# A change to a kernel

A Trainium2 kernel in Tile for eight cores. Each change is traced through the code before it is run; then its result is given, and at the end why.

## The inputs

From the reference program:

~~~python
kernel_name = 'mk_adj_preln_d2_adj_r2_659172'
_drawn_inputs = setup_float32
def setup_float32(seed: int=0):
    np.random.seed(seed)
    _w = jnp.asarray
    def _rec_inputs():
        import jax
        import jax.numpy as jnp
        _gk = jax.random.key(0)
        x = -0.0005207 + 1.001 * jax.random.normal(jax.random.fold_in(_gk, 1), (8192, 128), jnp.float32)
        _a = jax.random.bernoulli(jax.random.fold_in(_gk, 2), 0.00195312, (8192, 8192))
        _a = jnp.logical_or(_a, jnp.swapaxes(_a, -1, -2))
        _a = jnp.logical_or(_a, jnp.eye(8192, dtype=bool))
        _af = _a.astype(jnp.float32)
        adj = _af
        return (x, adj)
    x, adj = _rec_inputs()
    def _L0_gnn_setup():
        import jax, jax.numpy as jnp
        import numpy as np
        N = 4096
        D = 128
        ALPHA = 0.2
        NEG_INF = -9000000000000000.0
        key = jax.random.key(0)
        k1, k2, k3, k4, k5, k6 = jax.random.split(key, 6)
        inputs = jax.random.normal(k1, (N, D), dtype=jnp.float32)
        adj = (jax.random.uniform(k2, (N, N)) < 32.0 / N).astype(jnp.float32)
        adj = jnp.maximum(adj, jnp.eye(N, dtype=jnp.float32))
        cmt_weight = jax.random.uniform(k3, (N, 1), dtype=jnp.float32)
        W = jax.random.normal(k4, (D, D), dtype=jnp.float32) * (1.0 / np.sqrt(D))
        a1 = jax.random.normal(k5, (D, 1), dtype=jnp.float32) * 0.1
        a2 = jax.random.normal(k6, (D, 1), dtype=jnp.float32) * 0.1
        return {'inputs': inputs, 'adj': adj, 'cmt_weight': cmt_weight, 'W': W, 'a1': a1, 'a2': a2}
    _L0_gnn_all = _L0_gnn_setup()
    _L0_gnn_in = {k: v for k, v in _L0_gnn_all.items() if k in ('cmt_weight', 'W', 'a1', 'a2')}
    del _L0_gnn_all
    def _L1_gnn_setup():
        import jax, jax.numpy as jnp
        import numpy as np
        N = 10000
        D = 128
        F = 128
        K = F // 8
        key = jax.random.key(0)
        k1, k2, k3, k4, k5 = jax.random.split(key, 5)
        h = jax.random.normal(k1, (N, D), dtype=jnp.float32)
        adj = jax.random.uniform(k2, (N, N), dtype=jnp.float32)
        W1 = jax.random.normal(k3, (D, K), dtype=jnp.float32) * 0.05
        W2 = jax.random.normal(k4, (K, D, F), dtype=jnp.float32) * 0.05
        b = jax.random.normal(k5, (K, F), dtype=jnp.float32) * 0.05
        return {'h': h, 'adj': adj, 'W1': W1, 'W2': W2, 'b': b}
    _L1_gnn_all = _L1_gnn_setup()
    _L1_gnn_in = {k: v for k, v in _L1_gnn_all.items() if k in ('W1', 'W2', 'b')}
    del _L1_gnn_all
    return {'x': x, 'adj': adj, 'L0_gnn_cmt_weight': _L0_gnn_in['cmt_weight'], 'L0_gnn_W': _L0_gnn_in['W'], 'L0_gnn_a1': _L0_gnn_in['a1'], 'L0_gnn_a2': _L0_gnn_in['a2'], 'L1_gnn_W1': _L1_gnn_in['W1'], 'L1_gnn_W2': _L1_gnn_in['W2'], 'L1_gnn_b': _L1_gnn_in['b']}
def setup_float32(seed=0):
    import zlib
    import numpy as np
    out = dict(_drawn_inputs(seed))
    spreads = {}
    factors = {'L0_gnn_a1': 6.427, 'L1_gnn_b': 6.357}
    for name, (base, spread) in spreads.items():
        noise = np.random.default_rng([zlib.crc32(name.encode()), seed]).standard_normal(out[name].shape)
        drawn = base * np.exp(spread * noise) if base else spread * noise
        out[name] = jnp.asarray(drawn.astype(out[name].dtype))
    for name, factor in factors.items():
        out[name] = (out[name] * factor).astype(out[name].dtype)
    return out
def setup_inputs():
    return {k: jnp.asarray(v).astype(jnp.bfloat16) for k, v in setup_float32(0).items()}
~~~

## The kernel

This version passes the check below.

~~~python
from contextlib import ExitStack
from concourse import mybir
from concourse.masks import make_identity
BF = mybir.dt.bfloat16
F32 = mybir.dt.float32
A = mybir.AluOpType
AF = mybir.ActivationFunctionType
GROUPS = [list(range(8))]
R = 1024
D = 128
K = 16
NA = 6
NB = 2
WA = NA * 128
WB = NB * 128
EPS = 1e-5
TINY = 1e-32
SHIFT = 24.0
BIG = 2.0 ** 126
def input_shard_spec():
    rows = ("core_a", "core_b", "hbm")
    return {"x": (rows, None), "adj": (rows, None)}
def kernel(tc, ins, outs):
    nc = tc.nc
    x, adj, out = ins["x"], ins["adj"], outs[0]
    W, a1, a2 = ins["L0_gnn_W"], ins["L0_gnn_a1"], ins["L0_gnn_a2"]
    W1, W2, b = ins["L1_gnn_W1"], ins["L1_gnn_W2"], ins["L1_gnn_b"]
    unitsA = [(r, th * 4 + j) for th in range(2) for r in range(8) for j in range(4)]
    unitsB = [(r, jts) for r in range(8) for jts in ((0, 1, 2, 3), (4, 5, 6, 7))]
    NUA, NUB = len(unitsA), len(unitsB)
    with ExitStack() as st:
        st.enter_context(tc.manual_schedule())
        cp = st.enter_context(tc.sbuf_pool(name="const", bufs=1))
        wp = st.enter_context(tc.sbuf_pool(name="work", bufs=2))
        natp = st.enter_context(tc.sbuf_pool(name="nat", bufs=1))
        adjp = st.enter_context(tc.sbuf_pool(name="adjt", bufs=1))
        ep = st.enter_context(tc.sbuf_pool(name="ew", bufs=1))
        tp_ = st.enter_context(tc.psum_pool(name="tps", bufs=5))
        accp = st.enter_context(tc.psum_pool(name="accps", bufs=1))
        NNAT = 5
        NQ = 64
        nat = {}
        def load(q):
            th, r, Tq = q // 32, (q // 4) % 8, q % 4
            t = natp.tile([128, 2, 512], BF, name=f"nat{q}", offset=(q % NNAT) * 2048)
            j0 = r * R + th * 512
            nc.sync.dma_start(out=t[:], in_=adj[Tq * 256:(Tq + 1) * 256, j0:j0 + 512].rearrange("(p s) j -> p s j", s=2))
            nat[q] = t
        xs = cp.tile([128, 8, D], BF, name="xs", tag="xs")
        xr = x[:, :].rearrange("(T p s) d -> p T s d", p=128, s=2)
        for g in range(2):
            nc.sync.dma_start(out=xs[:, 4 * g:4 * g + 4, :].rearrange("p (T s) d -> p T s d", s=2), in_=xr[:, 2 * g:2 * g + 2])
        Wext = cp.tile([128, 128], BF, name="Wext")
        nc.scalar.dma_start(out=Wext[:], in_=W[:, :])
        a12 = cp.tile([128, 2], BF, name="a12")
        nc.scalar.dma_start(out=a12[:, 1:2], in_=a2[:, :])
        nc.scalar.dma_start(out=a12[:, 0:1], in_=a1[:, :])
        nc.scalar.preload_act_table_set("natural_log_exp_and_others")
        for q in range(NNAT):
            load(q)
        ident = cp.tile([128, 128], BF, name="ident")
        make_identity(nc, ident[:])
        W1s = cp.tile([128, K], BF, name="W1s")
        nc.gpsimd.dma_start(out=W1s[:], in_=W1[:, :])
        W2s = cp.tile([128, K, 128], BF, name="W2s")
        nc.gpsimd.dma_start(out=W2s[:], in_=W2[:, :, :].rearrange("k c f -> c k f"))
        bs = cp.tile([K, 128], BF, name="bs")
        nc.gpsimd.dma_start(out=bs[:], in_=b[:, :])
        eps_t = cp.tile([128, 1], F32, name="eps_t")
        nc.vector.memset(eps_t[:], EPS)
        sh_t = cp.tile([128, 1], F32, name="sh_t")
        nc.vector.memset(sh_t[:], -SHIFT)
        tiny = cp.tile([128, 128], BF, name="tiny")
        nc.vector.memset(tiny[:], TINY)
        mine = cp.tile([128, 9, 130], BF, name="mine", tag="m1")
        nc.vector.memset(mine[:, 8, 128:130], 8.0)
        Wp = cp.tile([128, 8, 9, 130], BF, name="Wp", tag="gather")
        XpA = [cp.tile([128, 8, 3, 128], BF, name=f"XpA{g}") for g in range(2)]
        c1 = tc.collective(replica_groups=GROUPS, shared_outs=[Wp[:], XpA[0][:], XpA[1][:]], sems=4)
        cc1 = c1.__enter__()
        adjT = {}
        msk = {}
        Pt = {}
        def T(q):
            th, r, Tq = q // 32, (q // 4) % 8, q % 4
            if Tq == 0:
                adjT[r, th] = adjp.tile([128, 4, R], BF, name=f"aT{q}")
            ps = tp_.tile([128, 4, 256], BF, name="pT", tag="t")
            for j in range(4):
                for i in range(2):
                    c = (j // 2) * 256 + j % 2
                    nc.tensor.transpose(ps[:, j, i * 128:(i + 1) * 128], nat[q][:, i, c:c + 255:2], ident[:])
            nc.scalar.copy(adjT[r, th][:, :, Tq * 256:(Tq + 1) * 256], ps[:])
            if q + NNAT < NQ:
                load(q + NNAT)
        def aT(r, jt, lo, hi):
            return adjT[r, jt // 4][:, jt % 4, lo:hi]
        def tile_of(u):
            if u < NUA:
                r, jt = unitsA[u]
                return r, (jt,), 0, WA
            r, jts = unitsB[u - NUA]
            return r, jts, WA, WB
        def mask_src(u):
            r, jts, lo, w = tile_of(u)
            return adjT[r, jts[0] // 4][:, jts[0] % 4:jts[0] % 4 + len(jts), lo:lo + w]
        def view(t, u):
            r, jts, lo, w = tile_of(u)
            return t[:, 0:len(jts) * w].rearrange("p (a b) -> p a b", b=w)
        def M_act(u):
            m = ep.tile([128, 1024], BF, name="msk", tag="m", bufs=3)
            nc.scalar.activation(view(m, u), mask_src(u), AF.Relu, scale=BIG)
            msk[u] = m
        def XMP(u, act_m, pool_p):
            r, jts, lo, w = tile_of(u)
            P = ep.tile([128, 1024], BF, name="P", tag="P", bufs=5)
            for n, jt in enumerate(jts):
                nc.vector.tensor_scalar(P[:, n * w:(n + 1) * w], Rb[:, lo:lo + w], Wp[:, r, jt, 129:130], None, op0=A.max)
            if not act_m:
                m = ep.tile([128, 1024], BF, name="msk", tag="m", bufs=3)
                nc.vector.tensor_scalar(view(m, u), mask_src(u), 0.0, None, op0=A.is_gt)
                msk[u] = m
            nw = len(jts) * w
            eng = nc.gpsimd if pool_p else nc.vector
            eng.tensor_tensor(P[:, 0:nw], P[:, 0:nw], msk[u][:, 0:nw], op=A.min if act_m else A.mult)
            Pt[u] = P
        accA = [accp.tile([128, 3, 129], F32, name=f"acc0_{g}", tag=f"a{g}") for g in range(2)]
        accB = accp.tile([128, 2, 129], F32, name="acc0_2", tag="b")
        def acc0(ib):
            return accA[ib // 3][:, ib % 3, :] if ib < NA else accB[:, ib - NA, :]
        def MM(u):
            r, jts, lo, w = tile_of(u)
            for n, jt in enumerate(jts):
                for i in range(w // 128):
                    ib = lo // 128 + i
                    nc.tensor.matmul(acc0(ib), Pt[u][:, n * w + i * 128:n * w + (i + 1) * 128], Wp[:, r, jt, 0:129],
                                     start=(u in (0, NUA) and n == 0 and ib in (0, 3, 6)), stop=False, skip_group_check=True)
        def ln_stats(src, nt):
            stats = wp.tile([128, nt, 6], F32, name="stats", tag="st")
            mv = wp.tile([128, nt, 2], F32, name="mv", tag="mv")
            rstd = wp.tile([128, nt], F32, name="rstd", tag="rs")
            for t in range(nt):
                nc.vector.bn_stats(stats[:, t, :], src(t))
            for t in range(nt):
                nc.vector.bn_aggr(mv[:, t, :], stats[:, t, :])
            nc.scalar.activation(rstd[:], mv[:, :, 1], AF.Ln, bias=eps_t[:, 0:1])
            nc.scalar.activation(rstd[:], rstd[:], AF.Exp, scale=-0.5)
            return mv, rstd
        def ln_norm(src, nt, mv, rstd):
            hn = wp.tile([128, nt, D], BF, name="hn", tag="hn") if nt == 4 else natp.tile([128, nt, D], BF, name=f"hn{nt}", offset=7168)
            for t in range(nt):
                nc.vector.tensor_scalar(hn[:, t, :], src(t), mv[:, t, 0:1], rstd[:, t:t + 1], op0=A.subtract, op1=A.mult)
            return hn
        def ln_T(hn, nt, dst):
            ps = tp_.tile([128, nt * 128], BF, name="ph", tag="t")
            for t in range(nt):
                nc.tensor.transpose(ps[:, t * 128:(t + 1) * 128], hn[:, t, :], ident[:])
            nc.scalar.activation(dst, ps[:], AF.Relu)
        hT = wp.tile([128, R], BF, name="hT", tag="hT", bufs=1)
        vq = cp.tile([128, 8], F32, name="vq")
        def proj(g):
            ps = tp_.tile([128, 4, 128], F32, name="pwh", tag="t")
            pf = tp_.tile([128, 4], F32, name="pf", tag="t")
            for t in range(4):
                nc.tensor.matmul(pf[:, t:t + 1], hT[:, (4 * g + t) * 128:(4 * g + t + 1) * 128], w2c[:], start=(t == 0), stop=(t == 3), skip_group_check=True)
            for t in range(4):
                nc.tensor.matmul(ps[:, t, :], hT[:, (4 * g + t) * 128:(4 * g + t + 1) * 128], Wext[:], start=(t == 0), stop=(t == 3), skip_group_check=True)
            nc.scalar.activation(vq[:, 4 * g:4 * g + 4], pf[:], AF.Exp, scale=0.2)
            nc.scalar.activation(mine[:, 4 * g:4 * g + 4, 129:130].rearrange("p a b -> p (a b)"), pf[:], AF.Exp, scale=0.8, bias=sh_t[:, 0:1])
            nc.vector.tensor_tensor(mine[:, 4 * g:4 * g + 4, 0:128], ps[:], vq[:, 4 * g:4 * g + 4].unsqueeze(2).to_broadcast([128, 4, 128]), op=A.mult)
            nc.vector.tensor_copy(mine[:, 4 * g:4 * g + 4, 128:129].rearrange("p a b -> p (a b)"), vq[:, 4 * g:4 * g + 4])
        def bcast(cc, sem, dst, src):
            return cc.remote_dma_broadcast_einops(dst, src, remote_sem=sem, repeat="R p t f -> S p R t f")
        s0 = lambda t: xs[:, t, :]
        s1 = lambda t: xs[:, 4 + t, :]
        mv0, rs0 = ln_stats(s0, 4)
        psw = tp_.tile([128, 128], BF, name="psw", tag="t")
        nc.tensor.transpose(psw[:], Wext[:], ident[:])
        WT = cp.tile([128, 128], BF, name="WT")
        nc.vector.tensor_copy(WT[:], psw[:])
        T(0)
        hn0 = ln_norm(s0, 4, mv0, rs0)
        mv1, rs1 = ln_stats(s1, 4)
        psa = tp_.tile([128, 2], F32, name="psa", tag="t")
        nc.tensor.matmul(psa[:], WT[:], a12[:], start=True, stop=True)
        ln_T(hn0, 4, hT[:, 0:512])
        w2c = cp.tile([128, 1], BF, name="w2c")
        nc.vector.tensor_copy(w2c[:], psa[:, 1:2])
        w1bc = cp.tile([128, 128], BF, name="w1bc")
        nc.vector.tensor_copy(w1bc[:], psa[:, 0:1].to_broadcast([128, 128]))
        hn1 = ln_norm(s1, 4, mv1, rs1)
        proj(0)
        inc0 = bcast(cc1, cc1.sems[0], Wp[:, :, 0:4, :], mine[:, 0:4, :])
        T(1)
        ln_T(hn1, 4, hT[:, 512:1024])
        proj(1)
        pse = tp_.tile([128, 128], F32, name="pse", tag="t")
        for t in range(8):
            nc.tensor.matmul(pse[:], hT[:, t * 128:(t + 1) * 128], Wext[:], start=(t == 0), stop=(t == 7))
        nc.vector.tensor_copy(mine[:, 8, 0:128], pse[:])
        inc1 = bcast(cc1, cc1.sems[1], Wp[:, :, 4:9, :], mine[:, 4:9, :])
        Rb = cp.tile([128, R], BF, name="Rb")
        for g in range(2):
            ps = tp_.tile([128, 512], F32, name="pr", tag="t")
            nc.tensor.matmul(ps[:], w1bc[:], hT[:, g * 512:(g + 1) * 512], start=True, stop=True)
            nc.scalar.activation(Rb[:, g * 512:(g + 1) * 512], ps[:], AF.Exp, scale=-0.8, bias=sh_t[:, 0:1])
            nc.vector.tensor_scalar(Rb[:, g * 512:(g + 1) * 512], Rb[:, g * 512:(g + 1) * 512], 1.0, None, op0=A.min)
        cc1.wait_inc(cc1.sems[0], inc0, acquire=[Wp[:, :, 0:4, :]])
        cc1.wait_inc(cc1.sems[1], inc1, acquire=[Wp[:, :, 4:9, :]])
        esum = cp.tile([128, 129], BF, name="esum")
        x1h = {}
        def x1(ib):
            return x1h["t"][:, ib, :]
        nodeT = {}
        GOFF = 4096
        def fin_items(h, tiles, subs, send):
            nt = len(tiles)
            t0 = tiles[0]
            rec = wp.tile([128, nt], F32, name="rec", tag="rec")
            xv = lambda t: x1(t0 + t)
            stt = {}
            def f0():
                for ib in tiles:
                    nc.tensor.matmul(acc0(ib), tiny[:], esum[:], start=False, stop=True, skip_group_check=True)
                for n, ib in enumerate(tiles):
                    nc.vector.reciprocal(rec[:, n:n + 1], acc0(ib)[:, 128:129])
                for n, ib in enumerate(tiles):
                    nc.scalar.activation(x1(ib), acc0(ib)[:, 0:128], AF.Relu, scale=rec[:, n:n + 1])
            def f1():
                v = x1h["t"][:, t0:t0 + nt, :]
                nc.vector.tensor_tensor(v, v, xs[:, t0:t0 + nt, :], op=A.add)
                stt["mv"], stt["rs"] = ln_stats(xv, nt)
            def f2():
                hn = ln_norm(xv, nt, stt["mv"], stt["rs"])
                h2T = wp.tile([128, nt * 128], BF, name="h2T", tag="hT", bufs=1)
                ln_T(hn, nt, h2T[:])
                stt["h2T"] = h2T
            def sub(n, ts):
                w = len(ts) * 128
                o = (ts[0] - t0) * 128
                hv = lambda: stt["h2T"][:, o:o + w]
                Gs = {}
                def f3():
                    ps = tp_.tile([K, w], F32, name="pn", tag="t")
                    nc.tensor.matmul(ps[:], W1s[:], hv(), start=True, stop=True)
                    nT = cp.tile([K, w], BF, name=f"nodeT{ts[0]}")
                    nc.scalar.copy(nT[:], ps[:])
                    for i, ib in enumerate(ts):
                        nodeT[ib] = nT[:, i * 128:(i + 1) * 128]
                    stt["px", n] = accp.tile([128, len(ts), 128], F32, name=f"px{h}{n}", tag=f"a{n}" if h == 0 else "b")
                def bc(k):
                    pb = tp_.tile([128, w], F32, name="pb", tag="t")
                    nc.tensor.matmul(pb[:], W1s[:, k:k + 1].to_broadcast([128, 128]), hv(), start=True, stop=True)
                    G = natp.tile([128, w], BF, name=f"G{h}{n}{k}", offset=GOFF + ((h + n) * K + k) % 4 * 768)
                    if h == 0 or k % 2:
                        nc.scalar.copy(G[:], pb[:])
                        nc.vector.tensor_tensor(G[:], G[:], hv(), op=A.mult)
                    else:
                        nc.vector.tensor_tensor(G[:], pb[:], hv(), op=A.mult)
                    Gs[k] = G
                def gm(k):
                    for i in range(len(ts)):
                        nc.tensor.matmul(stt["px", n][:, i, :], Gs[k][:, i * 128:(i + 1) * 128], W2s[:, k, :],
                                         start=(k == 0 and i == 0), stop=(k == K - 1), skip_group_check=True)
                def wk(k):
                    def f():
                        if k < K:
                            bc(k)
                        if k >= 2:
                            gm(k - 2)
                    return f
                def f4():
                    mx = natp.tile([128, len(ts), 128], BF, name=f"mx{h}{n}", offset=8704 + (h + n) % 2 * 768)
                    nc.scalar.copy(mx[:], stt["px", n][:])
                    send(n, mx)
                return [f3] + [wk(k) for k in range(K + 2)] + [f4]
            items = [f0, f1, f2]
            for n, ts in enumerate(subs):
                items += sub(n, ts)
            return items
        Xp = {}
        acc1 = []
        def l1_items(ts, src):
            items = []
            for ib in range(8):
                for r in range(8):
                    def f(ib=ib, r=r):
                        if not acc1:
                            acc1.extend(accp.tile([128, 4, 128], F32, name=f"acc1_{g}", tag=f"a{g}") for g in range(2))
                        for i, jt in enumerate(ts):
                            nc.tensor.matmul(acc1[ib // 4][:, ib % 4, :], aT(r, jt, ib * 128, (ib + 1) * 128), src()[:, r, i, :],
                                             start=(jt == 0 and r == 0 and ib % 4 == 0), stop=False, skip_group_check=True)
                    items.append(f)
            return items
        sends = {}
        def sendA(n, mx):
            sends[n] = bcast(cc1, cc1.sems[2 + n], XpA[n][:], mx[:])
        NU = NUA + NUB
        kinds, mm_at = {}, {}
        for u in range(NU):
            if u < NUA:
                act_m, pool_p = False, u % 2 == 1 and u < NUA - 2
            else:
                pool_p = (u - NUA) % 2 == 1 and u < NU - 2
                act_m = not pool_p
            kinds[u] = (act_m, pool_p)
            mm_at.setdefault(u + (3 if pool_p else 1), []).append(u)
        nT = 2
        AHEAD = 8
        while nT < AHEAD:
            T(nT)
            nT += 1
        finq, l1q = [], []
        doneA = 0
        for s in range(NU + 4):
            while nT < min(NQ, s + AHEAD + 1):
                T(nT)
                nT += 1
            if s + 1 < NU and kinds[s + 1][0]:
                M_act(s + 1)
            if s < NU:
                XMP(s, *kinds[s])
            if s == 2:
                with nc.allow_low_precision(reason="uniform weights of rows with no neighbour"):
                    nc.vector.tensor_reduce(esum[:], Wp[:, :, 8, 0:129].rearrange("p r f -> p f r"), axis=mybir.AxisListType.X, op=A.add)
            for m in mm_at.get(s, []):
                MM(m)
                doneA += m < NUA
                if doneA == NUA and m < NUA:
                    x1h["t"] = cp.tile([128, 8, D], F32, name="x1", tag="m1")
                    finq = fin_items(0, list(range(6)), [[0, 1, 2], [3, 4, 5]], sendA)
                    finq.pop(0)()
            if s > NUA:
                for _ in range(4 if s > NUA + 3 else 1):
                    if finq:
                        finq.pop(0)()
            if s == NUA + 12:
                cc1.wait_inc(cc1.sems[2], sends[0], acquire=[XpA[0][:]])
                l1q = l1_items([0, 1, 2], lambda: XpA[0])
            if s >= NUA + 12:
                for _ in range(4):
                    if l1q:
                        l1q.pop(0)()
        while finq:
            finq.pop(0)()
        cc1.wait_inc(cc1.sems[3], sends[1], acquire=[XpA[1][:]])
        c1.__exit__(None, None, None)
        XpB = natp.tile([128, 8, 2, 128], BF, name="XpB", offset=0)
        og = cp.tile([128, 8, 8, D], BF, name="og", tag="gather")
        c2 = tc.collective(replica_groups=GROUPS, shared_outs=[XpB[:], og[:]], sems=5)
        cc2 = c2.__enter__()
        def sendB(n, mx):
            sends[2] = bcast(cc2, cc2.sems[0], XpB[:], mx[:])
        l1q += l1_items([3, 4, 5], lambda: XpA[1])
        finq = fin_items(1, [6, 7], [[6, 7]], sendB)
        plan = [0, 8, 8, 4] + [2] * 18 + [0]
        for n, f in zip(plan, finq):
            f()
            for _ in range(n):
                if l1q:
                    l1q.pop(0)()
        for f in l1q:
            f()
        cc2.wait_inc(cc2.sems[0], sends[2], acquire=[XpB[:]])
        l1q = l1_items([6, 7], lambda: XpB)
        mo = cp.tile([128, 8, D], BF, name="mo", tag="xs")
        for pc in range(4):
            for ib in (2 * pc, 2 * pc + 1):
                nc.tensor.matmul(acc1[ib // 4][:, ib % 4, :], nodeT[ib], bs[:], start=False, stop=False, skip_group_check=True)
                for _ in range(8):
                    l1q.pop(0)()
            lo = (2 * pc) % 4
            nc.vector.scalar_tensor_tensor(mo[:, 2 * pc:2 * pc + 2, :], acc1[pc // 2][:, lo:lo + 2, :], 0.0, x1h["t"][:, 2 * pc:2 * pc + 2, :], op0=A.max, op1=A.add)
            inc = bcast(cc2, cc2.sems[1 + pc], og[:, :, 2 * pc:2 * pc + 2, :], mo[:, 2 * pc:2 * pc + 2, :])
            cc2.wait_inc(cc2.sems[1 + pc], inc, acquire=[og[:, :, 2 * pc:2 * pc + 2, :]])
        c2.__exit__(None, None, None)
        for pc in range(4):
            o = out[:, :].rearrange("(r T p s) d -> T p r (s d)", r=8, p=128, s=2)[pc]
            for g, eng in enumerate((nc.sync, nc.scalar)):
                eng.dma_start(out=o[:, 4 * g:4 * g + 4, :], in_=og[:, 4 * g:4 * g + 4, 2 * pc:2 * pc + 2, :].rearrange("p r s d -> p r (s d)"))
~~~

## The check

Each version is built for the chip and then run in the instruction-level simulator with its race detector on. The run must end, and the outputs must be finite and agree with the reference within bounds. A version can fail by a data race, a semaphore race, a deadlock, NaN or inf, wrong values, a read of memory that it has not written, or a refusal by the build. The simulator fills memory that was never written with NaN and refuses most reads of bytes that still belong to an earlier tile. Tile gives a tile its slot at its first write; tiles of one tag take their slots in the order in which the code first writes them, while other ready work may be reordered; a deadlock over slots is found when the kernel is built.

## Change 1, to the kernel above

~~~diff
--- before.py
+++ after.py
@@ -9,10 +9,6 @@
 R = 1024
 D = 128
 K = 16
-NA = 6
-NB = 2
-WA = NA * 128
-WB = NB * 128
 EPS = 1e-5
 TINY = 1e-32
 SHIFT = 24.0
@@ -25,24 +21,23 @@
     x, adj, out = ins["x"], ins["adj"], outs[0]
     W, a1, a2 = ins["L0_gnn_W"], ins["L0_gnn_a1"], ins["L0_gnn_a2"]
     W1, W2, b = ins["L1_gnn_W1"], ins["L1_gnn_W2"], ins["L1_gnn_b"]
-    unitsA = [(r, th * 4 + j) for th in range(2) for r in range(8) for j in range(4)]
-    unitsB = [(r, jts) for r in range(8) for jts in ((0, 1, 2, 3), (4, 5, 6, 7))]
-    NUA, NUB = len(unitsA), len(unitsB)
+    units = [(r, th * 4 + j) for th in range(2) for r in range(8) for j in range(4)]
+    NU = len(units)
     with ExitStack() as st:
         st.enter_context(tc.manual_schedule())
         cp = st.enter_context(tc.sbuf_pool(name="const", bufs=1))
         wp = st.enter_context(tc.sbuf_pool(name="work", bufs=2))
-        natp = st.enter_context(tc.sbuf_pool(name="nat", bufs=1))
+        sc = st.enter_context(tc.sbuf_pool(name="scratch", bufs=1))
         adjp = st.enter_context(tc.sbuf_pool(name="adjt", bufs=1))
-        ep = st.enter_context(tc.sbuf_pool(name="ew", bufs=1))
-        tp_ = st.enter_context(tc.psum_pool(name="tps", bufs=5))
+        tp_ = st.enter_context(tc.psum_pool(name="tps", bufs=4))
         accp = st.enter_context(tc.psum_pool(name="accps", bufs=1))
-        NNAT = 5
+        NNAT, NP, NM = 5, 5, 4
+        POFF, MOFF = NNAT * 2048, (NNAT + NP) * 2048
         NQ = 64
         nat = {}
         def load(q):
             th, r, Tq = q // 32, (q // 4) % 8, q % 4
-            t = natp.tile([128, 2, 512], BF, name=f"nat{q}", offset=(q % NNAT) * 2048)
+            t = sc.tile([128, 2, 512], BF, name=f"nat{q}", offset=(q % NNAT) * 2048)
             j0 = r * R + th * 512
             nc.sync.dma_start(out=t[:], in_=adj[Tq * 256:(Tq + 1) * 256, j0:j0 + 512].rearrange("(p s) j -> p s j", s=2))
             nat[q] = t
@@ -75,8 +70,7 @@
         mine = cp.tile([128, 9, 130], BF, name="mine", tag="m1")
         nc.vector.memset(mine[:, 8, 128:130], 8.0)
         Wp = cp.tile([128, 8, 9, 130], BF, name="Wp", tag="gather")
-        XpA = [cp.tile([128, 8, 3, 128], BF, name=f"XpA{g}") for g in range(2)]
-        c1 = tc.collective(replica_groups=GROUPS, shared_outs=[Wp[:], XpA[0][:], XpA[1][:]], sems=4)
+        c1 = tc.collective(replica_groups=GROUPS, shared_outs=[Wp[:]], sems=2)
         cc1 = c1.__enter__()
         adjT = {}
         msk = {}
@@ -95,46 +89,31 @@
                 load(q + NNAT)
         def aT(r, jt, lo, hi):
             return adjT[r, jt // 4][:, jt % 4, lo:hi]
-        def tile_of(u):
-            if u < NUA:
-                r, jt = unitsA[u]
-                return r, (jt,), 0, WA
-            r, jts = unitsB[u - NUA]
-            return r, jts, WA, WB
         def mask_src(u):
-            r, jts, lo, w = tile_of(u)
-            return adjT[r, jts[0] // 4][:, jts[0] % 4:jts[0] % 4 + len(jts), lo:lo + w]
-        def view(t, u):
-            r, jts, lo, w = tile_of(u)
-            return t[:, 0:len(jts) * w].rearrange("p (a b) -> p a b", b=w)
+            r, jt = units[u]
+            return adjT[r, jt // 4][:, jt % 4, :]
+        def mask_buf(u):
+            msk[u] = sc.tile([128, R], BF, name=f"msk{u}", offset=MOFF + (u % NM) * 2048)
+            return msk[u]
         def M_act(u):
-            m = ep.tile([128, 1024], BF, name="msk", tag="m", bufs=3)
-            nc.scalar.activation(view(m, u), mask_src(u), AF.Relu, scale=BIG)
-            msk[u] = m
+            nc.scalar.activation(mask_buf(u)[:], mask_src(u), AF.Relu, scale=BIG)
         def XMP(u, act_m, pool_p):
-            r, jts, lo, w = tile_of(u)
-            P = ep.tile([128, 1024], BF, name="P", tag="P", bufs=5)
-            for n, jt in enumerate(jts):
-                nc.vector.tensor_scalar(P[:, n * w:(n + 1) * w], Rb[:, lo:lo + w], Wp[:, r, jt, 129:130], None, op0=A.max)
+            r, jt = units[u]
+            P = sc.tile([128, R], BF, name=f"P{u}", offset=POFF + (u % NP) * 2048)
+            nc.vector.tensor_scalar(P[:], Rb[:], Wp[:, r, jt, 129:130], None, op0=A.max)
             if not act_m:
-                m = ep.tile([128, 1024], BF, name="msk", tag="m", bufs=3)
-                nc.vector.tensor_scalar(view(m, u), mask_src(u), 0.0, None, op0=A.is_gt)
-                msk[u] = m
-            nw = len(jts) * w
+                nc.vector.tensor_scalar(mask_buf(u)[:], mask_src(u), 0.0, None, op0=A.is_gt)
             eng = nc.gpsimd if pool_p else nc.vector
-            eng.tensor_tensor(P[:, 0:nw], P[:, 0:nw], msk[u][:, 0:nw], op=A.min if act_m else A.mult)
+            eng.tensor_tensor(P[:], P[:], msk[u][:], op=A.min if act_m else A.mult)
             Pt[u] = P
-        accA = [accp.tile([128, 3, 129], F32, name=f"acc0_{g}", tag=f"a{g}") for g in range(2)]
-        accB = accp.tile([128, 2, 129], F32, name="acc0_2", tag="b")
+        accs = [accp.tile([128, 3 if g < 2 else 2, 129], F32, name=f"acc0_{g}", tag=f"a{g}") for g in range(3)]
         def acc0(ib):
-            return accA[ib // 3][:, ib % 3, :] if ib < NA else accB[:, ib - NA, :]
+            return accs[ib // 3][:, ib % 3, :]
         def MM(u):
-            r, jts, lo, w = tile_of(u)
-            for n, jt in enumerate(jts):
-                for i in range(w // 128):
-                    ib = lo // 128 + i
-                    nc.tensor.matmul(acc0(ib), Pt[u][:, n * w + i * 128:n * w + (i + 1) * 128], Wp[:, r, jt, 0:129],
-                                     start=(u in (0, NUA) and n == 0 and ib in (0, 3, 6)), stop=False, skip_group_check=True)
+            r, jt = units[u]
+            for ib in range(8):
+                nc.tensor.matmul(acc0(ib), Pt[u][:, ib * 128:(ib + 1) * 128], Wp[:, r, jt, 0:129],
+                                 start=(u == 0 and ib % 3 == 0), stop=False, skip_group_check=True)
         def ln_stats(src, nt):
             stats = wp.tile([128, nt, 6], F32, name="stats", tag="st")
             mv = wp.tile([128, nt, 2], F32, name="mv", tag="mv")
@@ -147,7 +126,7 @@
             nc.scalar.activation(rstd[:], rstd[:], AF.Exp, scale=-0.5)
             return mv, rstd
         def ln_norm(src, nt, mv, rstd):
-            hn = wp.tile([128, nt, D], BF, name="hn", tag="hn") if nt == 4 else natp.tile([128, nt, D], BF, name=f"hn{nt}", offset=7168)
+            hn = wp.tile([128, nt, D], BF, name="hn", tag="hn")
             for t in range(nt):
                 nc.vector.tensor_scalar(hn[:, t, :], src(t), mv[:, t, 0:1], rstd[:, t:t + 1], op0=A.subtract, op1=A.mult)
             return hn
@@ -208,101 +187,11 @@
         cc1.wait_inc(cc1.sems[0], inc0, acquire=[Wp[:, :, 0:4, :]])
         cc1.wait_inc(cc1.sems[1], inc1, acquire=[Wp[:, :, 4:9, :]])
         esum = cp.tile([128, 129], BF, name="esum")
-        x1h = {}
-        def x1(ib):
-            return x1h["t"][:, ib, :]
-        nodeT = {}
-        GOFF = 4096
-        def fin_items(h, tiles, subs, send):
-            nt = len(tiles)
-            t0 = tiles[0]
-            rec = wp.tile([128, nt], F32, name="rec", tag="rec")
-            xv = lambda t: x1(t0 + t)
-            stt = {}
-            def f0():
-                for ib in tiles:
-                    nc.tensor.matmul(acc0(ib), tiny[:], esum[:], start=False, stop=True, skip_group_check=True)
-                for n, ib in enumerate(tiles):
-                    nc.vector.reciprocal(rec[:, n:n + 1], acc0(ib)[:, 128:129])
-                for n, ib in enumerate(tiles):
-                    nc.scalar.activation(x1(ib), acc0(ib)[:, 0:128], AF.Relu, scale=rec[:, n:n + 1])
-            def f1():
-                v = x1h["t"][:, t0:t0 + nt, :]
-                nc.vector.tensor_tensor(v, v, xs[:, t0:t0 + nt, :], op=A.add)
-                stt["mv"], stt["rs"] = ln_stats(xv, nt)
-            def f2():
-                hn = ln_norm(xv, nt, stt["mv"], stt["rs"])
-                h2T = wp.tile([128, nt * 128], BF, name="h2T", tag="hT", bufs=1)
-                ln_T(hn, nt, h2T[:])
-                stt["h2T"] = h2T
-            def sub(n, ts):
-                w = len(ts) * 128
-                o = (ts[0] - t0) * 128
-                hv = lambda: stt["h2T"][:, o:o + w]
-                Gs = {}
-                def f3():
-                    ps = tp_.tile([K, w], F32, name="pn", tag="t")
-                    nc.tensor.matmul(ps[:], W1s[:], hv(), start=True, stop=True)
-                    nT = cp.tile([K, w], BF, name=f"nodeT{ts[0]}")
-                    nc.scalar.copy(nT[:], ps[:])
-                    for i, ib in enumerate(ts):
-                        nodeT[ib] = nT[:, i * 128:(i + 1) * 128]
-                    stt["px", n] = accp.tile([128, len(ts), 128], F32, name=f"px{h}{n}", tag=f"a{n}" if h == 0 else "b")
-                def bc(k):
-                    pb = tp_.tile([128, w], F32, name="pb", tag="t")
-                    nc.tensor.matmul(pb[:], W1s[:, k:k + 1].to_broadcast([128, 128]), hv(), start=True, stop=True)
-                    G = natp.tile([128, w], BF, name=f"G{h}{n}{k}", offset=GOFF + ((h + n) * K + k) % 4 * 768)
-                    if h == 0 or k % 2:
-                        nc.scalar.copy(G[:], pb[:])
-                        nc.vector.tensor_tensor(G[:], G[:], hv(), op=A.mult)
-                    else:
-                        nc.vector.tensor_tensor(G[:], pb[:], hv(), op=A.mult)
-                    Gs[k] = G
-                def gm(k):
-                    for i in range(len(ts)):
-                        nc.tensor.matmul(stt["px", n][:, i, :], Gs[k][:, i * 128:(i + 1) * 128], W2s[:, k, :],
-                                         start=(k == 0 and i == 0), stop=(k == K - 1), skip_group_check=True)
-                def wk(k):
-                    def f():
-                        if k < K:
-                            bc(k)
-                        if k >= 2:
-                            gm(k - 2)
-                    return f
-                def f4():
-                    mx = natp.tile([128, len(ts), 128], BF, name=f"mx{h}{n}", offset=8704 + (h + n) % 2 * 768)
-                    nc.scalar.copy(mx[:], stt["px", n][:])
-                    send(n, mx)
-                return [f3] + [wk(k) for k in range(K + 2)] + [f4]
-            items = [f0, f1, f2]
-            for n, ts in enumerate(subs):
-                items += sub(n, ts)
-            return items
-        Xp = {}
-        acc1 = []
-        def l1_items(ts, src):
-            items = []
-            for ib in range(8):
-                for r in range(8):
-                    def f(ib=ib, r=r):
-                        if not acc1:
-                            acc1.extend(accp.tile([128, 4, 128], F32, name=f"acc1_{g}", tag=f"a{g}") for g in range(2))
-                        for i, jt in enumerate(ts):
-                            nc.tensor.matmul(acc1[ib // 4][:, ib % 4, :], aT(r, jt, ib * 128, (ib + 1) * 128), src()[:, r, i, :],
-                                             start=(jt == 0 and r == 0 and ib % 4 == 0), stop=False, skip_group_check=True)
-                    items.append(f)
-            return items
-        sends = {}
-        def sendA(n, mx):
-            sends[n] = bcast(cc1, cc1.sems[2 + n], XpA[n][:], mx[:])
-        NU = NUA + NUB
+        x1 = cp.tile([128, 8, D], F32, name="x1", tag="m1")
         kinds, mm_at = {}, {}
         for u in range(NU):
-            if u < NUA:
-                act_m, pool_p = False, u % 2 == 1 and u < NUA - 2
-            else:
-                pool_p = (u - NUA) % 2 == 1 and u < NU - 2
-                act_m = not pool_p
+            pool_p = u % 2 == 1 and u < NU - 2
+            act_m = not pool_p and u >= NU - 12
             kinds[u] = (act_m, pool_p)
             mm_at.setdefault(u + (3 if pool_p else 1), []).append(u)
         nT = 2
@@ -310,9 +199,7 @@
         while nT < AHEAD:
             T(nT)
             nT += 1
-        finq, l1q = [], []
-        doneA = 0
-        for s in range(NU + 4):
+        for s in range(NU + 2):
             while nT < min(NQ, s + AHEAD + 1):
                 T(nT)
                 nT += 1
@@ -325,54 +212,89 @@
                     nc.vector.tensor_reduce(esum[:], Wp[:, :, 8, 0:129].rearrange("p r f -> p f r"), axis=mybir.AxisListType.X, op=A.add)
             for m in mm_at.get(s, []):
                 MM(m)
-                doneA += m < NUA
-                if doneA == NUA and m < NUA:
-                    x1h["t"] = cp.tile([128, 8, D], F32, name="x1", tag="m1")
-                    finq = fin_items(0, list(range(6)), [[0, 1, 2], [3, 4, 5]], sendA)
-                    finq.pop(0)()
-            if s > NUA:
-                for _ in range(4 if s > NUA + 3 else 1):
-                    if finq:
-                        finq.pop(0)()
-            if s == NUA + 12:
-                cc1.wait_inc(cc1.sems[2], sends[0], acquire=[XpA[0][:]])
-                l1q = l1_items([0, 1, 2], lambda: XpA[0])
-            if s >= NUA + 12:
-                for _ in range(4):
-                    if l1q:
-                        l1q.pop(0)()
-        while finq:
-            finq.pop(0)()
-        cc1.wait_inc(cc1.sems[3], sends[1], acquire=[XpA[1][:]])
+        for ib in range(8):
+            nc.tensor.matmul(acc0(ib), tiny[:], esum[:], start=False, stop=True, skip_group_check=True)
         c1.__exit__(None, None, None)
-        XpB = natp.tile([128, 8, 2, 128], BF, name="XpB", offset=0)
-        og = cp.tile([128, 8, 8, D], BF, name="og", tag="gather")
-        c2 = tc.collective(replica_groups=GROUPS, shared_outs=[XpB[:], og[:]], sems=5)
+        Xp = cp.tile([128, 4, 8, 2, 128], BF, name="Xp", tag="gather")
+        og = sc.tile([128, 8, 8, D], BF, name="og", offset=0)
+        c2 = tc.collective(replica_groups=GROUPS, shared_outs=[Xp[:], og[:]], sems=8)
         cc2 = c2.__enter__()
-        def sendB(n, mx):
-            sends[2] = bcast(cc2, cc2.sems[0], XpB[:], mx[:])
-        l1q += l1_items([3, 4, 5], lambda: XpA[1])
-        finq = fin_items(1, [6, 7], [[6, 7]], sendB)
-        plan = [0, 8, 8, 4] + [2] * 18 + [0]
-        for n, f in zip(plan, finq):
-            f()
-            for _ in range(n):
-                if l1q:
-                    l1q.pop(0)()
-        for f in l1q:
-            f()
-        cc2.wait_inc(cc2.sems[0], sends[2], acquire=[XpB[:]])
-        l1q = l1_items([6, 7], lambda: XpB)
+        nodeT, h2T, px, Gs, sends = {}, {}, {}, {}, {}
+        def front(g):
+            ts = (2 * g, 2 * g + 1)
+            rec = wp.tile([128, 2], F32, name="rec", tag="rec")
+            for n, ib in enumerate(ts):
+                nc.vector.reciprocal(rec[:, n:n + 1], acc0(ib)[:, 128:129])
+            for n, ib in enumerate(ts):
+                nc.scalar.activation(x1[:, ib, :], acc0(ib)[:, 0:128], AF.Relu, scale=rec[:, n:n + 1])
+            v = x1[:, 2 * g:2 * g + 2, :]
+            nc.vector.tensor_tensor(v, v, xs[:, 2 * g:2 * g + 2, :], op=A.add)
+            xv = lambda t: x1[:, 2 * g + t, :]
+            mv, rstd = ln_stats(xv, 2)
+            hn = ln_norm(xv, 2, mv, rstd)
+            h2T[g] = wp.tile([128, 256], BF, name="h2T", tag="h2T", bufs=4)
+            ln_T(hn, 2, h2T[g][:])
+        def node(g):
+            ps = tp_.tile([K, 256], F32, name="pn", tag="t")
+            nc.tensor.matmul(ps[:], W1s[:], h2T[g][:], start=True, stop=True)
+            nodeT[g] = cp.tile([K, 256], BF, name=f"nodeT{g}")
+            nc.scalar.copy(nodeT[g][:], ps[:])
+            px[g] = accp.tile([128, 2, 128], F32, name=f"px{g}", tag=("a2", "d")[g % 2])
+        def bc(g, k):
+            pb = tp_.tile([128, 256], F32, name="pb", tag="t")
+            nc.tensor.matmul(pb[:], W1s[:, k:k + 1].to_broadcast([128, 128]), h2T[g][:], start=True, stop=True)
+            G = wp.tile([128, 256], BF, name="G", tag="G", bufs=4)
+            nc.scalar.copy(G[:], pb[:])
+            nc.vector.tensor_tensor(G[:], G[:], h2T[g][:], op=A.mult)
+            Gs[g, k] = G
+        def gm(g, k):
+            for i in range(2):
+                nc.tensor.matmul(px[g][:, i, :], Gs[g, k][:, i * 128:(i + 1) * 128], W2s[:, k, :],
+                                 start=(k == 0 and i == 0), stop=(k == K - 1), skip_group_check=True)
+        def send(g):
+            mx = wp.tile([128, 2, 128], BF, name="mx", tag="mx")
+            nc.scalar.copy(mx[:], px[g][:])
+            sends[g] = bcast(cc2, cc2.sems[g], Xp[:, g], mx[:])
+        acc1 = []
+        def l1(g, ib, r):
+            if not acc1:
+                acc1.extend(accp.tile([128, 4, 128], F32, name=f"acc1_{i}", tag=f"a{i}") for i in range(2))
+            for i in range(2):
+                nc.tensor.matmul(acc1[ib // 4][:, ib % 4, :], aT(r, 2 * g + i, ib * 128, (ib + 1) * 128), Xp[:, g, r, i, :],
+                                 start=(g == 0 and r == 0 and i == 0 and ib % 4 == 0), stop=False, skip_group_check=True)
+        LAG = 2
+        seq = [(g, k) for g in range(4) for k in range(K)]
+        front(0)
+        front(1)
+        for n in range(len(seq) + LAG):
+            if n < len(seq):
+                g, k = seq[n]
+                if k == 0:
+                    node(g)
+                if k == 6 and g in (0, 1):
+                    front(g + 2)
+                bc(g, k)
+            if n >= LAG:
+                g, k = seq[n - LAG]
+                gm(g, k)
+                if k == K - 1:
+                    send(g)
+        for g in range(3):
+            cc2.wait_inc(cc2.sems[g], sends[g], acquire=[Xp[:, g]])
+            for ib in range(8):
+                for r in range(8):
+                    l1(g, ib, r)
+        cc2.wait_inc(cc2.sems[3], sends[3], acquire=[Xp[:, 3]])
         mo = cp.tile([128, 8, D], BF, name="mo", tag="xs")
         for pc in range(4):
             for ib in (2 * pc, 2 * pc + 1):
-                nc.tensor.matmul(acc1[ib // 4][:, ib % 4, :], nodeT[ib], bs[:], start=False, stop=False, skip_group_check=True)
-                for _ in range(8):
-                    l1q.pop(0)()
+                nc.tensor.matmul(acc1[ib // 4][:, ib % 4, :], nodeT[pc][:, (ib % 2) * 128:(ib % 2 + 1) * 128], bs[:], start=False, stop=False, skip_group_check=True)
+                for r in range(8):
+                    l1(3, ib, r)
             lo = (2 * pc) % 4
-            nc.vector.scalar_tensor_tensor(mo[:, 2 * pc:2 * pc + 2, :], acc1[pc // 2][:, lo:lo + 2, :], 0.0, x1h["t"][:, 2 * pc:2 * pc + 2, :], op0=A.max, op1=A.add)
-            inc = bcast(cc2, cc2.sems[1 + pc], og[:, :, 2 * pc:2 * pc + 2, :], mo[:, 2 * pc:2 * pc + 2, :])
-            cc2.wait_inc(cc2.sems[1 + pc], inc, acquire=[og[:, :, 2 * pc:2 * pc + 2, :]])
+            nc.vector.scalar_tensor_tensor(mo[:, 2 * pc:2 * pc + 2, :], acc1[pc // 2][:, lo:lo + 2, :], 0.0, x1[:, 2 * pc:2 * pc + 2, :], op0=A.max, op1=A.add)
+            inc = bcast(cc2, cc2.sems[4 + pc], og[:, :, 2 * pc:2 * pc + 2, :], mo[:, 2 * pc:2 * pc + 2, :])
+            cc2.wait_inc(cc2.sems[4 + pc], inc, acquire=[og[:, :, 2 * pc:2 * pc + 2, :]])
         c2.__exit__(None, None, None)
         for pc in range(4):
             o = out[:, :].rearrange("(r T p s) d -> T p r (s d)", r=8, p=128, s=2)[pc]
~~~

### Trace

1. Hunks in order.
 - Constants `NA`, `NB`, `WA`, `WB` go. `units` holds 64 whole-row units and replaces `unitsA`/`unitsB`.
 - Pools: `sc` holds nat, P, masks and later `og` at explicit offsets. `tps` drops from 5 to 4 buffers.
 - `c1` shares only `Wp`, with 2 semaphores; `XpA` goes.
 - `mask_buf`, `M_act` and `XMP` use `MOFF`/`POFF` slots modulo 4 and 5.
 - `accs` are three PSUM tiles tagged a0, a1, a2. `MM` covers all eight row blocks.
 - `ln_norm` always takes tag `hn`. `fin_items` and `l1_items` are removed.
 - `kinds` is re-drawn and the main loop runs `NU + 2` steps.
 - The tail is rewritten: `tiny` matmuls, `Xp`, `og`, `c2` with 8 semaphores, `front`, `node`, `bc`, `gm`, `send`, `l1`, `LAG = 2`.

2. SBUF space. `sc` spans (5 + 5 + 4) * 2048 = 28672 bytes; `og` takes 8*8*128*2 = 16384 from offset 0, inside that span. The old `nat` reached 8704 + 1536 = 10240 and `ew` took 8 * 2048 = 16384, so this part grows by 2048. The two `XpA` tiles (6144 each) disappear. `Xp` is 4*8*2*128*2 = 16384, under the 18720 of `Wp` in the same tag. New work tags add 4*512 (`G`), 4*512 (`h2T`) and 2*512 (`mx`). The sum shrinks.

3. PSUM space. `tps` has 4 banks; `accps` has tags a0, a1, a2, d, one bank each (3*129*4 = 1548 bytes, 4*128*4 = 2048). Total 8 banks: it fits exactly.

4. Do four `tps` slots choke the opening part? First writes run psw, pT0, psa, ph, pf, pwh, and so on. The fifth, pf, needs psw's slot, and psw is read by `nc.vector.tensor_copy(WT[:], psw[:])`, written earlier. pwh needs pT0's slot, read by the copy in `T(0)`. The next needs psa's slot, read by the `w2c` and `w1bc` copies that precede `proj(0)`. Each reader is already issued ahead of the tile that needs its slot, so no cycle arises here.

5. P and mask rotation. `P` of unit s evicts unit s-5; a pool unit is multiplied at u+3 = s-2 at the latest, so its matmuls are issued earlier. `M_act(s + 1)` evicts mask s-3, whose multiply was issued in step s-3. At u = 63, `pool_p` is false and `act_m` true; `mm_at` places it at 64, and pool unit 61 also at 64, within `range(66)`. Unit u needs transposes up to 4*(u//4)+3, and at step s the loop has emitted up to s+8, which covers `M_act(s + 1)` as well.

6. Accumulator flags. `start=(u == 0 and ib % 3 == 0)` fires at ib 0, 3, 6: the first matmul in each of the three banks. The Trainium skill's PSUM page says this clears a whole bank's bits, so ib 1, 2, 4, 5, 7 overwrite on first arrival and accumulate later. Sound. The `tiny` matmuls follow in the same PE stream.

7. Tags in the tail. `x1` shares `m1` with `mine`, whose last readers are the broadcasts, waited on before the main loop. `mo` shares `xs`, last read in `front(3)`, well before the first `mo` write. `Xp` follows `Wp` in `gather` after `c1.__exit__`, with the last `Wp` readers (unit 63's matmuls) already written.

8. PSUM tag a2 is the place with two users close together. `accs[2]` is `acc0_2` with `tag=f"a{g}"`, thus a2, holding ib 6 and 7. `px[g]` takes `tag=("a2", "d")[g % 2]`, so `px[0]` is a2 and `px[1]` is d. With `bufs=1`, `px[0]` can get its slot only once every access of `acc0_2` is done. Are ib 6 and 7 read before `px[0]` is first written?

9. By hand. `front(g)` reads blocks 2g and 2g+1: front(0) reads 0,1 (a0); front(1) reads 2 (a0), 3 (a1); front(2) reads 4,5 (a1); front(3) reads 6,7 (a2). `front(0)` and `front(1)` precede the loop. Inside it, `if k == 6 and g in (0, 1): front(g + 2)` puts front(2) at n = 6 and front(3) at n = 16 + 6 = 22.
 `px[0]`'s first write is `gm(0, 0)`, at n = LAG = 2. So the first writer of the new a2 tile comes twenty trips before the last readers of the old one.

10. Can front(3)'s reads slip ahead on their own queues? They are `nc.vector.reciprocal(rec..., acc0(ib)[:, 128:129])` and a ScalarE `activation`. Before them on VectorE and ScalarE stand the `bc` copies and multiplies for n = 3 to 21. `nc.scalar.copy(G[:], pb[:])` at n = 3 needs the `pb` matmul of n = 3, which stands after `gm(0, 0)` on PE. The PSUM and TensorE pages state that ScalarE and VectorE queues are strict FIFO and that matmuls start in program order. `tc.manual_schedule()` is entered, and no printed line moves front(3) earlier.
 To slip ahead, front(3)'s reads would have to pass all of those.

11. The cycle: `gm(0, 0)` on PE waits for a2's release; release waits for front(3)'s reciprocal and activation; those wait, in queue order, for the n = 3 copy; that waits for the n = 3 `pb` matmul, queued behind `gm(0, 0)`. This does not depend on timing.

12. Remaining places. `px[1]` in d is fresh. `px[2]` in a2 starts at n = 34, after `send(0)` at n = 17. `acc1` on a0 and a1 starts after all fronts. `h2T` has four buffers for four groups. Semaphores 0 to 7 of `c2` are each used once. `mx` is bf16, matching `Xp`. `nodeT[pc]` gives a 128-column slice for each ib. Nothing else fails.

13. Weighing: the a2 reuse is certain on the order as written, and a slot deadlock is detected when the kernel is built. Were the slot handed over early, front(3) would instead read bytes belonging to `px[0]`, but tags wait for release, so the cycle is expected first. Forecast: deadlock.

Verdict before the run: it deadlocks (chance of passing: 4 in 100).

### Result

The version deadlocked.

~~~text
concourse.bass_interp.DeadlockException: Deadlock detected!
Tile px0_1941 (needed by I-1957, InstMatmult from kernel.py::252) is waiting for a slot of tag 'a2' of pool 'accps' (bufs=1); all of that tag's slots are held by acc0_2_158.
If the tiles on a line above must be live at the same time, raise bufs= for their tag or give some of them another tag.
Core 0, ins I-1958, InstMatmult from kernel.py::252 deadlocked waiting for instruction I-1957, InstMatmult from kernel.py::252 to start in instruction I-1958
Core 0, ins I-1960, InstMatmult from kernel.py::245 deadlocked waiting for instruction I-1958, InstMatmult from kernel.py::252 to start in instruction I-1960
Core 0, ins I-1962, InstTensorCopy from kernel.py::247 deadlocked waiting for instruction I-1960, InstMatmult from kernel.py::245 to complete in instruction I-1962
Core 0, ins I-1963, InstTensorTensor from kernel.py::248 deadlocked waiting for instruction I-1962, InstTensorCopy from kernel.py::247 to complete in instruction I-1963
Core 0, ins I-1964, InstMatmult from kernel.py::252 deadlocked waiting for instruction I-1957, InstMatmult from kernel.py::252 to start in instruction I-1964
Core 0, ins I-1964, InstMatmult from kernel.py::252 deadlocked waiting for instruction I-1960, InstMatmult from kernel.py::245 to start in instruction I-1964
Core 0, ins I-1967, InstMatmult from kernel.py::245 deadlocked waiting for instruction I-1965, InstMatmult from
~~~

## Trying a fix

Step 11 of the trace found this fault. I-1957 is the first matmul of `gm(0, 0)`: `px0` waits for `acc0_2`'s slot of 'a2', while I-1960, the next `pb` matmul, stands behind it. A repair must issue `front(3)` before n = 2. Moving its call needs no further bank.

~~~diff
--- before.py
+++ after.py
@@ -272,6 +272,6 @@
                 if k == 0:
                     node(g)
-                if k == 6 and g in (0, 1):
-                    front(g + 2)
+                if g == 0 and k < 2:
+                    front(k + 2)
                 bc(g, k)
             if n >= LAG:
~~~

`front(2)` now comes at n = 0 and `front(3)` at n = 1, so the last readers of `acc0_2` precede `gm(0, 0)` at n = 2. The four `h2T` buffers still hold the four groups, and each reader of a `tps` slot is written before the tile that takes it over. No space total changes. The remaining risk is a fault in the rewritten tail or in collective `c2` that the deadlock hid; the count of its slots and semaphores found none. Chance of passing: 88 in 100.

The patched version passed the check.

The run confirms that issuing `front(3)` at n = 1 removes the cycle; nothing was run on a chip. The patch cures the fault but gives up the later places of `front(2)` and `front(3)`, n = 6 and n = 22. "A repair must issue `front(3)` before n = 2" is too strong: ahead of `gm(0, 0)` within that trip is enough, and tags that keep both `px[0]` and `px[1]` off a2 would avoid this wait too, though that was not run. Swapping the two tags in `("a2", "d")[g % 2]` alone would not: `px[1]` is first written at n = 18, before `front(3)` at n = 22.

## Why change 1 failed

The deciding rule: a tag with one buffer passes to a new tile only after the last reads of the old one, and those reads may not stand in queue order behind work that needs the new tile. The in-order engine queues come from the Trainium skill's PSUM page. The original kernel takes `px` tags only after `f0` has read the tiles.

The build stops while the instructions are being ordered, so no program exists and nothing reaches a chip.

The trace in hindsight. Steps 8 to 11 decided it. Step 7 is false where it says the `mine` broadcasts are "waited on before the main loop": `wait_inc` executes nothing there, and later accesses to `Wp` wait for its counts; the reuse of tag `m1` rests on Tile's release of `mine`. The recount of the banks (4 + 4), of `px[2]` at n = 34 after `send(0)` at n = 17, and of the scratch bytes agrees. That the patched version passed supports the space sums and the remaining tail in simulation.

To carry over. When a one-buffer tag is reused, compare the place of the new tile's first write with the place of the old tile's last read, in a software-pipelined loop trip by trip and within a trip as well; if the read has to wait for work that itself stands behind that write, the build deadlocks.
